# A change to a kernel

A Trainium2 kernel in raw Bass. Each change is traced through the code before it is run; then its result is given, and at the end why.

## The inputs

From the reference program:

~~~python
kernel_name = 'mk_flamingo_gated_d2_seqx_r8_944c7f'
~~~

The reference program's inputs, by name, type and shape:

~~~text
x: float32 [4, 256, 256]
ctx_2048: float32 [4, 256, 256]
mask_BxS2_ik0: int32 [4, 256]
g_xattn: float32 [2]
g_ffn: float32 [2]
L0_xattn_Wq: float32 [256, 256]
L0_xattn_bq: float32 [256]
L0_xattn_Wk: float32 [256, 256]
L0_xattn_bk: float32 [256]
L0_xattn_Wv: float32 [256, 256]
L0_xattn_bv: float32 [256]
L0_xattn_Wo: float32 [256, 256]
L0_xattn_bo: float32 [256]
L0_xattn_ln_gamma: float32 [256]
L0_xattn_ln_beta: float32 [256]
L0_xattn_residual_scale: float32 []
L0_ffn_W1: float32 [7, 256, 256]
L0_ffn_Wg: float32 [7, 256, 256]
L0_ffn_W2: float32 [7, 256, 256]
L0_ffn_Ws1: float32 [256, 256]
L0_ffn_Wsg: float32 [256, 256]
L0_ffn_Ws2: float32 [256, 256]
L0_ffn_gate_w: float32 [256, 7]
L0_ffn_gate_b: float32 [7]
L0_ffn_biases: float32 [7]
L1_xattn_Wi: float32 [768, 16]
L1_xattn_bi: float32 [16]
L1_xattn_Wf: float32 [768, 16]
L1_xattn_bf: float32 [16]
L1_xattn_ln_scale: float32 [256]
L1_ffn_w_gate: float32 [1024, 256]
L1_ffn_w_up: float32 [1024, 256]
L1_ffn_w_down: float32 [256, 1024]
~~~

## The kernel

This version passes the check below. Parts that the changes do not touch are left out, as marked.

~~~python
from contextlib import ExitStack
import numpy as np
import concourse.bass as bass
from concourse import mybir
P = 128
F32, F32R, BF16, U32, I32, F8 = (mybir.dt.float32, mybir.dt.float32r, mybir.dt.bfloat16, mybir.dt.uint32, mybir.dt.int32,
                                 mybir.dt.float8e4)
ALU = mybir.AluOpType
ACT = mybir.ActivationFunctionType
AX = mybir.AxisListType
K_TERM = (0, 0, 0, 1, 1, 1, 2, 2)
Q_TERM = (0, 1, 2, 0, 1, 2, 0, 1)
# ... lines 13 to 15 left out
ROOT_SEED, ROOT_C, ROOT_K = 0x5F370000, 2.989, 0.503195
# ... lines 17 to 19 left out
    def add(self, instruction):
        instruction.then_inc(self.sem, 1)
        self.n += 1
        return self.n
    def wait(self, n=None):
        self.engine.wait_ge(self.sem, self.n if n is None else n)
# ... lines 26 to 31 left out
def turned_by(*what):
    return 1 + max(TURNS.index(t) for t in what)
# ... lines 34 to 39 left out
tanh_steps = lambda w: sum(v // 2 not in SILU_STEPS for v in range(w + 1))
PE_WORK = dict(gate=1, up=1, out=1, score=1, values=1, cell_score=1, cell_values=1, gate_up=1, down=1)
def weave(main, side, keep=False):
    work = [sum(PE_WORK.get(name, 0) for name, _ in (m if isinstance(m, list) else [m])) for m in main]
    out, done, passed = [], 0, 0
    for m, w in zip(main, work):
        out.append(m)
        passed += w
        upto = len(side) * passed // (sum(work) or 1)
        out += side[done:upto]
        done = max(done, upto)
    out += side[done:]
# ... lines 52 to 54 left out
def step_order(NX):
    st = lambda name, *ix: [(name, i) for i in (ix or (0,))]
    plan = st("key_masks") + st("ln_in", 0) + st("turn", 0, 1, 2) + st("bias_turn") + st("project", 0) + st("turn", 3)
    plan += st("ln_out", 0) + st("project", 2) + st("turn", 4, 5) + st("mask_turn") + st("project", 1)
# ... lines 59 to 75 left out
    plan += st("ln_out", 1) + flat(attention(1)) + st("v_project", 1) + st("tanh")
# ... lines 77 to 81 left out
    plan += st("delta_in", 0) + second[0] + st("delta_out", 0) + second[1] + second[2] + st("ln_in", 2) + second[3] + st("ln_out", 2)
    plan += st("xt", 0) + second[4] + st("route", 0)
    def expert(k, mx=None):
        now = st("gate", 2 * k) + st("up", 2 * k)
        if SPLIT_FROM < k + 1 < 2 * NX:
            now += st("w_split", k + 1)
        if k:
            now += st("out", 2 * k - 2)
        if mx is not None and mx < 12:
            now += st("mx_quantise", mx)
# ... lines 92 to 101 left out
    plan += st("w_split", 3) + st("x_split", 0)
    chain = st("delta_in", 1) + st("delta_out", 1) + st("ln_in", 3) + st("ln_out", 3)
    plan += weave(expert(3, 0) + expert(4, 1) + expert(5, 2), chain)
    plan += weave(expert(6, 3), st("xt", 1) + st("route", 1)) + st("x_split", 1) + expert(7, 4)
    def cells(g, first=0, more=()):
        units = []
        for j in range(8):
# ... lines 109 to 114 left out
            if g > first:
                if j == 2:
                    u = st("cell_values", g - 1) + u + st("cell_values_copy", g - 1)
                if j == 5:
                    u = st("turn3", g - 1) + u + st("cell_normalise", g - 1)
            units.append(u + (more[j] if j < len(more) else []))
        return units
    def cells_end(g):
        return [st("cell_values", g) + st("cell_values_copy", g), st("turn3", g) + st("cell_normalise", g)]
    def prepare(n):
        return st("ln_in", 4 + n) + st("ln_out", 4 + n) + st("xt", 2 + n) + st("q_high", 2 * n, 2 * n + 1) \
            + st("gate_rows", n) + st("q_split", 2 * n) + st("gate_math", n) + st("q_split", 2 * n + 1)
    def finish(b):
        return [st("cell_in", b), st("cell_mid", b), st("cell_out", b), st("ln_in", 6 + b), st("ln_out", 6 + b)]
# ... lines 129 to 135 left out
    plan += st("out", 30, 31) + st("accumulate", 30, 31) + st("quantise", 0)
    line = [(2, 0), (3, 1), (4, 2), (5, None), (6, 3), (7, 4), (8, None), (9, 5), (10, 6), (11, 7)]
    def stage_d(j):
# ... lines 139 to 147 left out
        return [now("last", 4, True) + early, part(0), part(1) + late, now("quantise", 0) + now("down", 3, True)]
    ready = prepare(1)
    plan += ready[:2] + st("q_turn", 0) + st("quantise", 1) + flat(stage_d(0)[:3]) + ready[2:] + st("q_turn", 1) + flat(stage_d(0)[3:]) + st("turn_gates", 1)
# ... lines 151 to 158 left out
def flamingo_layers(nc, a, out):
    B, S, D = a["x"].shape
    NT = B * S // P
    KC = D // P
    H = 16
    HD = D // H
# ... lines 165 to 168 left out
    HALF = 512
    NH = B * S // HALF
    TH = HALF // P
    VS = HD + 1
    LN_EPS, CELL_EPS = 1e-5, 1e-6
    with ExitStack() as ctx_:
# ... lines 175 to 182 left out
        x = sb("x", [P, NT, D])
        ctx = sb("ctx", [P, NT, D])
        ctxT = sb("ctxT", [P, KC, NT * P])
        xnT = sb("xnT", [P, KC, NT * P])
        tok = sb("tok", [P, NT, D])
        wT = sb("wT", [P, 4, KC, D])
# ... lines 189 to 193 left out
        wexp = sb("wexp", [P, WR, 3, KC, D])
# ... lines 195 to 208 left out
        wdT = sb("wdT", [P, NI // P, D], BF16)
# ... lines 210 to 226 left out
        arows = sb("arows", [P, 4, D])
        bv, bo, lng, lnb = (arows[:, q, :] for q in range(4))
        lsc = sb("lsc", [P, D])
# ... lines 230 to 245 left out
        mv = sb("mv", [P, NT, 2])
        ve = sb("ve", [P, 8, TH])
        ri = sb("ri", [P, 8, TH])
        ru = sb("ru", [P, 2, TH])
        dve_ = sb("dve_", [P, 2, TH])
        dri = sb("dri", [P, 2, TH])
        lg = sb("lg", [P, 8, TH, NE])
        lgs = sb("lgs", [P, 6, TH])
        cmp_ = sb("cmp_", [P, 2, TH, NE, NE])
# ... lines 255 to 260 left out
        hst = lambda q, b: hstat[:, q, b, :]
# ... lines 262 to 269 left out
        q_batch = {0: 0, 1: 1, 5: 2, 8: 3}.get
        q_tile = {2: 0, 3: 1, 4: 2, 6: 3, 7: 4, 9: 5, 10: 6, 11: 7}.get
        NQ = NT + B
        q_wide = lambda k: 2 * D if q_tile(k) is None else NI
        def q_source(k):
            if q_tile(k) is not None:
                return inter[:, q_tile(k) % 2, :]
            return tok[:, 2 * q_batch(k):2 * q_batch(k) + 2, :].rearrange("p t d -> p (t d)")
        dexp_slot = lambda w: dexp[:, w % 2, :] if w < 32 or w % 4 < 2 else silu_sb[:, w % 2, 0:384]
        probs_r = sb_rounded("probs_r", [P, 2, HC, 2 * S], "probs")
        tok_r = sb_rounded("tok_r", [P, NT, D], "tok")
        parts_r = sb_rounded("parts_r", [P, KC, HALF], "parts")
        xnT_r = sb_rounded("xnT_r", [P, KC, NT * P], "xnT")
        wexp_r = sb_rounded("wexp_r", [P, WR, 3, KC, D], "wexp")
        w_high = [probs_r[:, q, :, 384:512] for q in range(2)]
        x_high = [tok_r[:, TH * n:TH * n + TH, :].rearrange("p i d -> p (i d)").rearrange("p (c t) -> p c t", c=KC)
                  for n in range(2)]
        x_low = [parts_r[:, :, :], xnT_r[:, :, HALF:2 * HALF]]
        bank = ctx_.enter_context(nc.psum_tensor("bank", [P, 8, 512], F32))
        part_dram = nc.dram_tensor("part_dram", (2, 4, 3, P, HALF), BF16, kind="Internal").ap()
        names = """ctx_loaded0 ctx_loaded1 x_loaded0 x_loaded1 qkb_loaded mask_loaded bv_loaded small_loaded late_loaded router_loaded gate_loaded
            idf_made idb_made vones_made consts_made gscaled tanh_done x_beta
            mask_copied later_made small_turned bias_placed mask_placed
            turned evacuated projected kmask_made key_rows0 key_rows1 query_rows0 query_rows1 v_projected v_placed
            normed xt_turned xt_evacuated ck_stored cq_stored
            scores_done exp_done clamp_done pv_done pv_copied t1_done ctx_normed t2_done t2_copied
            wo_done wo_biased
# ... lines 297 to 303 stand in the diff
        names += [f"{n}_loaded{i}" for n in ("wg", "w2") for i in range(WR)]
        names += [f"{n}_stacked{u}" for n in "kq" for u in range(4)]
        s = {n: sem(n) for n in names}
        block = ctx_.enter_context(nc.Block())
        tiles = lambda ap: ap.rearrange("b s d -> (b s) d").rearrange("(i p) d -> p i d", p=P)
        rows = lambda ap: ap.rearrange("(c p) d -> p c d", p=P)
        x_dram, ctx_dram, out_dram = tiles(a["x"]), tiles(a["ctx_2048"]), tiles(out)
        def stack_load(eng, dst, slot, which, unit, terms, signal):
            for g in range(8):
                src = part_dram[which, unit, terms[g]].rearrange("(j r) t -> r j t", r=16)
                eng.dma_start(dst[16 * g:16 * g + 16, slot, :, :], src).then_inc(signal, 16)
        def load_weight(eng, w):
            eng.dma_start(wraw[:, w, :, :], rows(a["L0_xattn_" + W_NAMES[w]])).then_inc(s[f"w_loaded{w}"], 16)
        def store_parts(eng, which, u, signal, count):
            eng.dma_start(part_dram[which, u].rearrange("a p t -> p a t"), parts[:, u, :, :]).then_inc(s[signal], 16)
            eng.wait_ge(s[signal], 16 * count)
        def score_probs(u):
            g, jj = u // 4, u % 4
            heads = probs[:, g % 2, :, :].rearrange("p (r a) t -> p a r t", a=2)
            return heads[:, jj % 2, 2 * (jj // 2):2 * (jj // 2) + 2, :]
        def group(g):
            return g // 4, g // 2 % 2, 2 * (g // 4) + g % 2, (g % 2) * S
        def cell_group(g):
            return g // 4, g % 2, g // 2, (g // 2 % 2) * S, 2 * (g // 4) + g % 2
        small_loads = [
            (rs[:, :], a["L0_xattn_residual_scale"].partition_broadcast(P)),
            (gates[:, 0:2], a["g_xattn"].partition_broadcast(P)), (gates[:, 2:4], a["g_ffn"].partition_broadcast(P)),
            (lng[:, :], a["L0_xattn_ln_gamma"].partition_broadcast(P)), (lnb[:, :], a["L0_xattn_ln_beta"].partition_broadcast(P)),
            (bo[:, :], a["L0_xattn_bo"].partition_broadcast(P)), (lsc[:, :], a["L1_xattn_ln_scale"].partition_broadcast(P)),
            (gb[:, :], a["L0_ffn_gate_b"].partition_broadcast(P)), (gbias[:, :], a["L0_ffn_biases"].partition_broadcast(P)),
        ]
        NSMALL = len(small_loads)
        NK = 2 * (NE + 1)
        NMX = 12
        plan = step_order(NE + 1)
        ln_order = [i for name, i in plan if name == "ln_out"]
        project_order = [i for name, i in plan if name == "project"]
        def projected_by(u):
            return project_order.index(u) + 1
        def ln_tiles(k):
            return range(TH * (k % 2), TH * (k % 2) + TH) if k < 6 else range(2 * (k - 6), 2 * (k - 6) + 2)
        def ln_stat(ap, k):
            return ap[:, k, :] if k < 6 else ap[:, 6 + (k - 6) // 2, 2 * (k % 2):2 * (k % 2) + 2]
        def normed_by(k):
            return sum(len(ln_tiles(q)) for q in ln_order[:ln_order.index(k) + 1])
        @block.sync
        def _(sp):
            load_ctx = lambda n: sp.dma_start(ctx[:, 4 * n:4 * n + 4, :], ctx_dram[:, 4 * n:4 * n + 4, :]).then_inc(s[f"ctx_loaded{n}"], 16)
            load_ctx(0)
            load_weight(sp, 0)
            load_weight(sp, 2)
            load_ctx(1)
            sp.dma_start(bv[:, :], a["L0_xattn_bv"].partition_broadcast(P)).then_inc(s["bv_loaded"], 16)
            for dst, src in small_loads[:3]:
                sp.dma_start(dst, src, allow_slow_non_contiguous=True).then_inc(s["small_loaded"], 16)
            for dst, src in small_loads[3:]:
                sp.dma_start(dst, src, allow_slow_non_contiguous=True).then_inc(s["late_loaded"], 16)
            sp.dma_start(gw[:, :, :], rows(a["L0_ffn_gate_w"])).then_inc(s["router_loaded"], 16)
            def load_expert(k, which):
                e = k % (NE + 1)
                for j in which:
                    src = a["L0_ffn_Ws" + "1g2"[j]] if e == 0 else a["L0_ffn_W" + "1g2"[j]][e - 1]
                    signal = s[f"w2_loaded{k % WR}" if j == 2 else f"wg_loaded{k % WR}"]
                    sp.dma_start(wexp[:, k % WR, j, :, :], rows(src)).then_inc(signal, 16)
            def load_mx(i):
                if i < 8:
                    src = a["L1_ffn_w_" + ("gate" if i < 4 else "up")].rearrange("(r p) d -> p r d", p=P)[:, 2 * (i % 4):2 * (i % 4) + 2, :]
# ... lines 371 to 389 left out
            def mx_quantise(i):
# ... lines 391 to 393 left out
            def q_split(u):
                sp.wait_ge(s[f"q_split{u % 2}"], u // 2 + 1)
                store_parts(sp, 0, u, "cq_stored", u + 1)
                if u >= 2:
                    sp.wait_ge(s["qk_done"], 8 * (u + 1))
# ... lines 399 to 405 left out
            def cell_values(g):
                if g in (2, 3):
                    sp.wait_ge(s["qk_done"], 8 * (g + 1))
# ... lines 409 to 413 left out
            steps = dict(up=up, out=out, mx_quantise=mx_quantise, q_split=q_split, ln_in=ln_in,
                         cell_values=cell_values, last=last)
            for name, i in plan:
                if name in steps:
                    steps[name](i)
            sp.wait_ge(s["out_stored"], 16 * NT)
        @block.gpsimd
        def _(gp):
# ... lines 422 to 428 left out
            for j, bb in enumerate(("bk", "bq")):
# ... lines 430 to 435 left out
            blocks = lambda ap: ap.unsqueeze(2).broadcast_to([P, ap.shape[1], 32])
            def mx_quantise(i):
# ... lines 438 to 441 left out
                seq.add(gp.tensor_tensor(y, y, grid, ALU.subtract))
# ... lines 443 to 446 left out
            def quantise(k):
# ... lines 448 to 459 left out
            gp.tensor_scalar(lsc[:, :], lsc[:, :], tg[:, 1:2], 1.0, ALU.mult, ALU.mult).then_inc(s["gscaled"], 1)
            seq.wait(k)
            gp.wait_ge(s["normed"], NT)
            for i in range(TH):
                gp.tensor_tensor(x[:, i, :], x[:, i, :], lnb[:, :], ALU.add).then_inc(s["x_beta"], 1)
            for i in range(TH, NT):
# ... lines 466 to 481 left out
            for b in range(B):
                for j, nm in enumerate(("bi", "bf")):
                    gp.dma_start(bif[32 * b:32 * b + H, j:j + 1], a["L1_xattn_" + nm].rearrange("(h o) -> h o", o=1)).then_inc(s["gate_loaded"], 16)
            for j, nm in enumerate(("Wi", "Wf")):
                for r in range(3):
                    gp.dma_start(wgi[:, r, :, j, :], a["L1_xattn_" + nm][r * D:(r + 1) * D, :].rearrange("(c p) h -> p c h", p=P)).then_inc(s["gate_loaded"], 16)
            gp.wait_ge(s["evacuated"], len(TURNS))
            gp.wait_ge(s["a_done"], 2)
            for u in range(4):
# ... lines 491 to 494 left out
                seq.add(gp.tensor_tensor(rest, src, parts[:, u, 0, :], ALU.subtract))
# ... lines 496 to 498 left out
                gp.tensor_tensor(parts[:, u, 2, :], rest, parts[:, u, 1, :], ALU.subtract).then_inc(s["kl1"], 1)
# ... lines 500 to 509 left out
            for i in range(NT):
                gp.tensor_scalar(vaug[:, i, 0:H * VS].rearrange("p (h v) -> p h v", v=VS)[:, :, 0:HD],
                                 ctx[:, i, :].rearrange("p (h v) -> p h v", v=HD), 1.0, 1.0, ALU.mult, ALU.mult).then_inc(s["ctx_v_placed"], 1)
            def w_split(k):
                gp.wait_ge(s["w_high_ready"], k - SPLIT_FROM + 1)
                raw = wexp[:, k % WR, 0:2, :, :].rearrange("p j c d -> p (j c d)").rearrange("p (q o) -> p q o", o=P)
                low = wexp_r[:, k % WR, 0:2, :, :].rearrange("p j c d -> p (j c d)").rearrange("p (q o) -> p q o", o=P)
                gp.tensor_tensor(low, raw, w_high[k % 2].bitcast(F32), ALU.subtract).then_inc(s["w_low_ready"], 1)
            def x_split(n):
                gp.wait_ge(s["x_high_ready"], n + 1)
                gp.wait_ge(s["logits_done"], n + 1)
                if n == 0:
                    gp.wait_ge(s["ck_stored"], 16 * 4)
                gp.tensor_tensor(x_low[n], xnT[:, :, HALF * n:HALF * n + HALF], x_high[n].bitcast(F32),
                                 ALU.subtract).then_inc(s["x_low_ready"], 1)
            def q_split(u):
                if u % 2 == 0:
                    return
                n, c = u // 2, u % 2
                gp.wait_ge(s["qh1"], u + 1)
                seq.add(gp.tensor_tensor(mt1, xnT[:, c, HALF * n:HALF * n + HALF], parts[:, u, 0, :], ALU.subtract))
                seq.wait()
# ... lines 532 to 542 stand in the diff
        @block.tensor
        def _(pe):
            read_by = {}
            def claim(b, reader, count):
                if b in read_by:
                    pe.wait_ge(*read_by[b])
                read_by[b] = (s[reader], count)
            def warm_up():
                pe.wait_ge(s["idb_made"], 1)
                for _ in range(8):
                    pe.matmul(bank[:, 6, :].rearrange("p (q t) -> p q t", q=4), identb[:, :],
                              identb[:, :].unsqueeze(1).broadcast_to([P, 4, P]), start=True, stop=True)
            def bias_turn(_):
                pe.wait_ge(s["qkb_loaded"], 32)
                claim(7, "bias_placed", 3)
                pe.transpose(bank[:, 7, 0:2 * KC], bias_rows, identf[0:2 * KC, 0:2 * KC]).then_inc(s["small_turned"], 1)
            def mask_turn(_):
                pe.wait_ge(s["mask_copied"], 1)
                claim(7, "mask_placed", 1)
                pe.transpose(bank[:, 7, 0:NT], mask_f, identf[0:NT, 0:NT]).then_inc(s["small_turned"], 1)
            def turn(f):
# ... lines 564 to 568 left out
                if kind == "ctx":
                    n, c = at
                    pe.wait_ge(s[f"ctx_loaded{n}"], 16)
                    blocks = [ctx[:, TH * n + q, P * c:P * c + P] for q in range(4)]
                elif kind == "x":
                    n, c = at
                    pe.wait_ge(s["normed"], normed_by(n))
                    blocks = [tok[:, TH * n + q, P * c:P * c + P] for q in range(4)]
# ... lines 577 to 580 left out
                for q, blk in enumerate(blocks):
# ... lines 582 to 593 left out
            def v_project(w):
                pe.wait_ge(s["evacuated"], turned_by(("w", 2), ("ctx", w // 2, 0), ("ctx", w // 2, 1)))
                claim(4 + w % 2, "v_placed", w + 1)
                for t in range(2):
                    for k in range(KC):
                        i = 2 * w + t
                        m = pe.matmul(bank[:, 4 + w % 2, D * t:D * t + D], ctxT[:, k, P * i:P * i + P], wT[:, 2, k, :],
# ... lines 601 to 641 left out
            def turn2(g):
# ... lines 643 to 645 left out
                for tt in range(2):
                    m = pe.transpose(bank[:, 7, P * tt:P * tt + P], tok[:, 2 * b + tt, P * c:P * c + P], identf[:, :])
                m.then_inc(s["t2_done"], 1)
            def wo(w):
# ... lines 650 to 653 left out
                for t in range(2):
                    for k in range(KC):
                        i = 2 * w + t
                        m = pe.matmul(bank[:, bk, D * t:D * t + D], xnT[:, k, P * i:P * i + P], wT[:, 3, k, :],
                                      start=(k == 0), stop=(k == KC - 1))
                m.then_inc(s["wo_done"], 1)
            def xt(u):
                use, n = 1 + u // 2, u % 2
                pe.wait_ge(s["normed"], normed_by(2 * use + n))
                for c in range(KC):
                    claim(XT_BANK[u] + c, "xt_evacuated", 2 * u + c + 1)
                    for q in range(4):
                        m = pe.transpose(bank[:, XT_BANK[u] + c, P * q:P * q + P], tok[:, 4 * n + q, P * c:P * c + P], identf[:, :])
                    m.then_inc(s["xt_turned"], 1)
            def route(n):
# ... lines 669 to 671 left out
                for t in range(TH):
                    for k in range(KC):
                        i = TH * n + t
# ... lines 675 to 677 left out
            def half_hidden(w, bk, reader, count, done):
# ... lines 679 to 681 left out
                for kk in range(KC):
# ... lines 683 to 689 left out
                    for q, (lhs, rhs) in enumerate(terms):
                        mm = pe.matmul(bank[:, bk, :], lhs, rhs, start=(kk == 0 and q == 0),
                                       stop=(kk == KC - 1 and q == len(terms) - 1))
                mm.then_inc(s[done], 1)
# ... lines 694 to 704 left out
            def out(o):
# ... lines 706 to 709 left out
                for t in range(2):
                    for m in range(2):
                        col = P * (2 * pair + t)
                        mm = pe.matmul(bank[:, 2 + pair, D * t:D * t + D], hid[k % 2][m][:, col:col + P],
# ... lines 714 to 733 left out
            def turn_gates(n):
# ... lines 735 to 738 left out
                for q, row in enumerate((2, 5)):
# ... lines 740 to 743 left out
            def cell_exponent(w):
# ... lines 745 to 747 left out
                claim(bk, "d_done", 2 * (w + 1))
                pe.wait_ge(s["mb_ready"], 3 * 2 * (n + 1))
                hot = sel[:, HC * c + j:HC * c + j + 1].broadcast_to([96, P])
# ... lines 751 to 753 left out
                pe.matmul(bank[:, bk, S:384], hot, mb[:, b, P:S], start=False, stop=True,
                          skip_group_check=True).then_inc(s["e_done"], 1)
            def cell_score(w):
# ... lines 757 to 759 left out
                claim(bk, "c_done", w + 1)
# ... lines 761 to 763 left out
                pe.matmul(bank[:, bk, S:384], krep[:, slot, j, col + P:col + S], qrep[:, slot, j, col + P:col + S],
                          start=True, stop=True).then_inc(s["qk_done"], 1)
            def cell_values(g):
                _, c, b, _, _ = cell_group(g)
                pe.wait_ge(s["c_done"], 8 * (g + 1))
                if g == 0:
                    pe.wait_ge(s["ctx_v_placed"], NT)
                claim(6, "pvc_copied", g + 1)
# ... lines 772 to 780 left out
                m.then_inc(s["pvc_done"], 1)
            def turn3(g):
                pe.wait_ge(s["pvc_copied"], g + 1)
                claim(7, "h_placed", g + 1)
                turn_heads(pvs[:, g % 2, :], s["t3_done"])
            def q_turn(k):
# ... lines 787 to 790 left out
                b = q_batch(k)
# ... lines 792 to 810 left out
            def down(i):
                pe.wait_ge(s["it_copied"], i + 1)
                claim(4 + i % 2, "x_final", i + 1)
                for k in range(8):
                    m = pe.matmul(bank[:, 4 + i % 2, 0:D], itT[:, i % 2, k, :], wdT[:, k, :], start=(k == 0), stop=(k == 7))
                m.then_inc(s["dn_done"], 1)
            warm_up()
            steps = dict(bias_turn=bias_turn, mask_turn=mask_turn, turn=turn, project=project, v_project=v_project, score=score, values=values, turn1=turn1, turn2=turn2,
# ... lines 819 to 821 left out
            for name, i in plan:
                if name in steps:
                    steps[name](i)
        @block.scalar
        def _(act):
# ... lines 827 to 839 left out
            def bias_turn(_):
                act.wait_ge(s["small_turned"], 1)
                act.wait_ge(s["kmask_made"], 2)
                for parity in range(2):
                    act.activation(bkm[:, parity, :], bank[:, 7, 0:KC], ACT.Copy, scale=kmask[:, parity:parity + 1]).then_inc(s["bias_placed"], 1)
                act.activation(bqk[:, :, :].rearrange("p j c -> p (j c)"), bank[:, 7, 0:2 * KC], ACT.Copy).then_inc(s["bias_placed"], 1)
            def project(u):
# ... lines 847 to 856 left out
                for parity in range(2):
                    act.activation(krows[:, parity, c, HALF * n:HALF * n + HALF], bank[:, PROJECT_BANK[u], :], ACT.Identity,
                                   bias=bkm[:, parity, c:c + 1], scale=kmask[:, parity:parity + 1]).then_inc(s[f"key_rows{c}"], 1)
# ... lines 860 to 862 left out
            def score(u):
# ... lines 864 to 870 left out
                act.activation(score_probs(u), bank[:, bk:bk + 2, :], ACT.Exp,
                               scale=1.0 / float(np.sqrt(HD))).then_inc(s["exp_done"], 1)
            def w_split(k):
# ... lines 874 to 880 left out
            def x_split(n):
# ... lines 882 to 889 left out
            def cell_values_copy(g):
                act.wait_ge(s["pvc_done"], g + 1)
                if g >= 2:
                    act.wait_ge(s["t3_done"], g - 1)
                act.activation(pvs[:, g % 2, :], bank[:, 6, :], ACT.Copy).then_inc(s["pvc_copied"], 1)
# ... lines 895 to 906 left out
            def gate(w):
# ... lines 908 to 911 left out
                act.activation(silu_sb[:, w % 2, :], bank[:, 0, :], ACT.Silu if direct else ACT.Tanh, scale=1.0 if direct else 0.5).then_inc(s["sigmoid_done"], 1)
# ... lines 913 to 930 left out
            def gate_rows(n):
                r = slice(64 * n, 64 * n + 64)
                act.wait_ge(s["gate_z"], n + 1)
                k = seq.add(act.activation(gtmp[r, 5, :], gtmp[r, 5, :], ACT.Exp, scale=-1.0))
                seq.wait(k)
                act.activation(gtmp[r, 5, :], gtmp[r, 5, :], ACT.Ln, bias=1.0).then_inc(s["gate_abs"], 1)
            def gate_math(n):
                r = slice(64 * n, 64 * n + 64)
                act.wait_ge(s["em_in"], n + 1)
                act.activation(gtmp[r, 5, :], gtmp[r, 1, :], ACT.Exp, scale=-1.0).then_inc(s["em_out"], 1)
# ... lines 941 to 943 left out
            def cell_exponent(w):
# ... lines 945 to 947 left out
                act.wait_ge(s["e_done"], w + 1)
                act.wait_ge(s["ge_copied"], n + 1)
                if w >= 2:
                    act.wait_ge(s["c_done"], w - 1 if w < 36 else w - 3)
                row = 32 * (b % 2) + HC * c + j
                act.activation(dexp_slot(w)[:, 0:S], bank[:, bk, 0:S], ACT.Exp,
                               bias=geT[:, n, 0, 0, row:row + 1]).then_inc(s["d_done"], 1)
                act.activation(dexp_slot(w)[:, S:384], bank[:, bk, S:384], ACT.Exp,
                               bias=geT[:, n, 0, 1, row:row + 1]).then_inc(s["d_done"], 1)
            def cell_in(n):
                act.wait_ge(s["h_centred"], n + 1)
                act.activation(mt[:, n % 2, :], tok[:, 2 * n:2 * n + 2, :].rearrange("p t d -> p (t d)"), ACT.Square).then_inc(s["h_squared"], 1)
            def q_turn(k):
                act.wait_ge(s["q_turned"], k + 1)
                b = q_batch(k)
                if b is not None:
                    act.activation(xqT[:, :, S * b:S * b + S], bank[:, 6, 0:S].bitcast(BF16).rearrange("p (c t) -> p c t", c=2),
                                   ACT.Copy).then_inc(s["xqt_copied"], 1)
                    return
                i = q_tile(k)
                if i >= 2:
                    act.wait_ge(s["dn_done"], i - 1)
                act.activation(itT[:, i % 2, :, :].rearrange("p k t -> p (k t)"), bank[:, 6 + i % 2, :].bitcast(BF16),
                               ACT.Copy).then_inc(s["it_copied"], 1)
            def gate_up(y):
                act.wait_ge(s["gu_done"], y + 1)
                if y >= 2:
                    act.wait_ge(s["inter_ready"], y - 1)
                act.activation(sil2[:, y % 2, :], bank[:, 2 * (y % 2), :], ACT.Silu).then_inc(s["sil_done"], 1)
            steps = dict(turn=turn, project=project, tanh=tanh, score=score, values_copy=values_copy, turn2_copy=turn2_copy,
                         bias_turn=bias_turn, cell_values_copy=cell_values_copy, w_split=w_split, x_split=x_split, xt=xt, route=route,
                         gate=gate, mx_turn=mx_turn, q_high=q_high, gate_rows=gate_rows, gate_math=gate_math,
                         turn_gates=turn_gates, cell_exponent=cell_exponent, cell_in=cell_in, q_turn=q_turn, gate_up=gate_up)
            for name, i in plan:
                if name in steps:
                    steps[name](i)
# ... lines 984 to 990 stand in the diff
                seq.add(v.tensor_tensor(g, w, y, ALU.mult))
                seq.wait()
                seq.add(v.tensor_tensor(u, g, y, ALU.mult))
                seq.wait()
                seq.add(v.scalar_tensor_tensor(g, u, ROOT_C, g, ALU.subtract, ALU.mult))
                seq.add(v.scalar_tensor_tensor(y, u, ROOT_C, y, ALU.subtract, ALU.mult))
                seq.wait()
                seq.add(v.tensor_tensor(u, g, y, ALU.mult))
                seq.wait()
# ... lines 1000 to 1012 stand in the diff
                seq.wait(m)
                for i in tiles:
# ... lines 1015 to 1029 stand in the diff
                if u not in (1, 2, 3):
                    return
                v.wait_ge(s["bias_placed"], 3)
                v.wait_ge(s["projected"], projected_by(u))
                src = bank[:, PROJECT_BANK[u], :]
                if u % 2 == 1:
                    v.tensor_scalar(qrows[:, c, HALF * n:HALF * n + HALF], src, bqk[:, 1, c:c + 1], None,
                                    ALU.add).then_inc(s["query_rows0"], 1)
                    return
                for parity in range(2):
                    v.tensor_scalar(krows[:, parity, 1, HALF * n:HALF * n + HALF], src, bqk[:, 0, 1:2], kmask[:, parity:parity + 1],
                                    ALU.add, ALU.mult).then_inc(s["key_rows1"], 1)
            def key_masks(_):
                v.wait_ge(s["idf_made"], 1)
                strips = identf[:, :].rearrange("p (r a d) -> p a r d", a=2, d=HD)
                for parity in range(2):
                    v.tensor_reduce(kmask[:, parity:parity + 1], strips[:, parity, :, :], AX.XY, ALU.add).then_inc(s["kmask_made"], 1)
                v.wait_ge(s["kmask_made"], 2)
            def mask_turn(_):
                v.wait_ge(s["mask_loaded"], 16)
# ... lines 1050 to 1055 left out
            def v_project(w):
# ... lines 1057 to 1060 left out
                v.tensor_tensor(vaug[:, 2 * w:2 * w + 2, 0:H * VS].rearrange("p t (h v) -> p t h v", v=VS)[:, :, :, 0:HD],
                                bank[:, 4 + w % 2, :].rearrange("p (t h v) -> p t h v", t=2, v=HD),
                                bv[:, :].rearrange("p (h v) -> p h v", v=HD).unsqueeze(1).broadcast_to([P, 2, H, HD]),
# ... lines 1064 to 1080 left out
            def normalise(g):
# ... lines 1082 to 1084 left out
                k = seq.add(v.tensor_scalar(rsum[:, 0, :].rearrange("p (t h) -> p t h", t=2), t[:, :, :, HD], 1.0 + 1e-8, None, ALU.mult))
# ... lines 1086 to 1088 left out
                dst = tok[:, 2 * b:2 * b + 2, P * c:P * c + P].rearrange("p t (h v) -> p t h v", v=HD)
                v.tensor_tensor(dst, t[:, :, :, 0:HD],
                                rsum[:, 1, :].rearrange("p (t h) -> p t h", t=2).unsqueeze(3).broadcast_to([P, 2, HC, HD]),
                                ALU.mult).then_inc(s["ctx_normed"], 1)
            def wo(w):
# ... lines 1094 to 1096 left out
                v.tensor_tensor(tok[:, 2 * w:2 * w + 2, :], bank[:, 4 + w % 2, :].rearrange("p (t d) -> p t d", t=2),
                                bo[:, :].unsqueeze(1).broadcast_to([P, 2, D]), ALU.add).then_inc(s["wo_biased"], 1)
            def delta_in(n):
                i0 = TH * n
                v.wait_ge(s["wo_biased"], 2 * n + 2)
                for i in range(i0, i0 + TH):
                    seq.add(v.bn_stats(st[:, i, :], tok[:, i, :]))
                seq.wait()
                for i in range(i0, i0 + TH):
                    seq.add(v.bn_aggr(mv[:, i, :], st[:, i, :]))
                seq.wait()
                seq.add(v.tensor_scalar(dve_[:, n, :], mv[:, i0:i0 + TH, 1], rs2[:, 1:2], LN_EPS, ALU.mult, ALU.add))
                inverse_root(dri[:, n, :], dve_[:, n, :], ru[:, 0, :], ru[:, 1, :])
                seq.wait()
                seq.add(v.tensor_scalar(dri[:, n, :], dri[:, n, :], rs2[:, 0:1], None, ALU.mult))
            def delta_out(n):
                i0 = TH * n
                seq.wait()
                v.wait_ge(s["gscaled"], 2)
                v.wait_ge(s["x_beta"], i0 + TH)
                for i in range(i0, i0 + TH):
                    seq.add(v.scalar_tensor_tensor(tok[:, i, :], tok[:, i, :], mv[:, i, 0:1], lng[:, :], ALU.subtract, ALU.mult))
                seq.wait()
                for i in range(i0, i0 + TH):
                    seq.add(v.scalar_tensor_tensor(x[:, i, :], tok[:, i, :], dri[:, n, i - i0:i - i0 + 1], x[:, i, :], ALU.mult, ALU.add))
                seq.wait()
            def route(n):
                bc = lambda ap: ap.unsqueeze(2).broadcast_to([P, TH, NE])
# ... lines 1125 to 1127 left out
                v.tensor_tensor(lgt, bank[:, XT_BANK[n], 0:8 * TH].rearrange("p (t e) -> p t e", e=8)[:, :, 0:NE],
                                gb[:, :].unsqueeze(1).broadcast_to([P, TH, NE]), ALU.add).then_inc(s["logits_read"], 1)
# ... lines 1130 to 1132 left out
                v.tensor_tensor(lg[:, 0, :, :], lgt, bc(lgs[:, 0, :]), ALU.subtract).then_inc(s["rexp_in"], 1)
# ... lines 1134 to 1140 left out
                seq.add(v.tensor_tensor(lg[:, 4, :, :], lg[:, 3, :, :], gbias[:, :].unsqueeze(1).broadcast_to([P, TH, NE]), ALU.add))
                seq.wait()
                mine = lg[:, 4, :, :].unsqueeze(3).broadcast_to([P, TH, NE, NE])
                other = lg[:, 4, :, :].unsqueeze(2).broadcast_to([P, TH, NE, NE])
# ... lines 1145 to 1147 left out
                seq.add(v.tensor_tensor(cmp_[:, 1, :, :, :], cmp_[:, 1, :, :, :], later[:, :, :].unsqueeze(1).broadcast_to([P, TH, NE, NE]), ALU.mult))
# ... lines 1149 to 1163 left out
                i0 = TH * n
                seq.add(v.tensor_tensor(cw[:, i0:i0 + TH, 1:NE + 1], lg[:, 7, :, :], bc(lgs[:, 5, :]), ALU.mult))
                seq.add(v.tensor_scalar(cw[:, i0:i0 + TH, 0:1], lg[:, 6, :, 0:1], 0.0, tgh[:, :], ALU.mult, ALU.add))
# ... lines 1167 to 1180 left out
            def accumulate(o):
# ... lines 1182 to 1184 left out
                for t in range(2):
                    i = TH * n + 2 * pair + t
                    if e >= 1:
                        v.wait_ge(s["x2_acc"], TH * (k - 1) + 2 * pair + t + 1)
                    v.scalar_tensor_tensor(x[:, i, :], bank[:, 2 + pair, D * t:D * t + D], cw[:, i, e:e + 1], x[:, i, :],
                                           ALU.mult, ALU.add).then_inc(s["x2_acc"], 1)
            b3 = lambda ap: ap.rearrange("p (b e) -> p b e", e=32)
            blocks = lambda ap: ap.unsqueeze(2).broadcast_to([P, ap.shape[1], 32])
# ... lines 1193 to 1197 left out
            def mx_quantise(i):
# ... lines 1199 to 1216 left out
            def q_split(u):
# ... lines 1218 to 1221 left out
                seq.add(v.tensor_tensor(mt2, xnT[:, c, HALF * n:HALF * n + HALF], parts[:, u, 0, :], ALU.subtract))
# ... lines 1223 to 1225 left out
                v.tensor_tensor(parts[:, u, 2, :], mt2, parts[:, u, 1, :], ALU.subtract).then_inc(s["q_split0"], 1)
# ... lines 1227 to 1235 left out
            def gate_math(n):
# ... lines 1237 to 1240 left out
                seq.add(v.tensor_tensor_scan(row(3), row(4), row(5), 0.0, ALU.add, ALU.subtract))
                seq.wait()
                seq.add(v.tensor_tensor(row(2), row(1), row(3), ALU.subtract))
# ... lines 1244 to 1249 left out
                seq.add(v.scalar_tensor_tensor(row(4), row(0), -1.0, npart[r, 0, :], ALU.mult, ALU.subtract))
# ... lines 1251 to 1253 left out
                seq.add(v.tensor_tensor(npart[r, 2, :], row(4), npart[r, 1, :], ALU.subtract))
# ... lines 1255 to 1258 left out
            def cell_score(w):
                g, j = w // 8, w % 8
                v.wait_ge(s["qk_done"], w + 1)
                v.wait_ge(s["d_done"], 2 * (w + 1))
                if w == 0:
                    v.wait_ge(s["pv_done"], 8)
                if g >= 2 and j == 0:
                    v.wait_ge(s["pvc_done"], g - 1)
                v.scalar_tensor_tensor(probs[:, g % 2, j, 0:384], bank[:, cell_bank(w)[1], 0:384], 1.0 / float(np.sqrt(HD)),
                                       dexp_slot(w), ALU.mult, ALU.mult).then_inc(s["c_done"], 1)
            def cell_normalise(g):
                n, c, b, _, _ = cell_group(g)
                v.wait_ge(s["t3_done"], g + 1)
                v.wait_ge(s["ge_copied"], n + 1)
                v.wait_ge(s["xt_turned"], 4 + 2 * n + 2)
                t = bank[:, 7, :].rearrange("p (t h v) -> p t h v", t=2, v=32)
                row = 32 * (b % 2) + HC * c
                r2 = lambda q: rsum[:, q, :].rearrange("p (t h) -> p t h", t=2)
                seq.add(v.scalar_tensor_tensor(r2(0), t[:, :, :, HD], -1.0, geT[:, n, 1, :, row:row + HC], ALU.mult, ALU.max))
                seq.wait()
                seq.add(v.tensor_tensor(r2(0), t[:, :, :, HD], r2(0), ALU.max))
                seq.wait()
                seq.add(v.tensor_scalar(r2(0), r2(0), CELL_EPS, None, ALU.add))
                seq.wait()
                seq.add(v.reciprocal(rsum[:, 1, :], rsum[:, 0, :]))
                seq.wait()
                dst = tok[:, 2 * b:2 * b + 2, P * c:P * c + P].rearrange("p t (h v) -> p t h v", v=HD)
                v.tensor_tensor(dst, t[:, :, :, 0:HD], r2(1).unsqueeze(3).broadcast_to([P, 2, HC, HD]), ALU.mult).then_inc(s["h_placed"], 1)
            def cell_in(b):
                v.wait_ge(s["h_placed"], 2 * (b + 1))
# ... lines 1289 to 1317 stand in the diff
                    v.wait_ge(s["mx_quant"], NMX)
                if k >= 2:
                    v.wait_ge(s["q_ready"], k - 1)
                block_top(src, mam[:, 0:wide // 32], row(0))
                seq.add(v.tensor_scalar(row(1), row(0), 2.0 ** -120, None, ALU.max))
                seq.wait()
                seq.add(v.tensor_scalar(row(2).bitcast(I32), row(1).bitcast(I32), -1.0, float(0x7F000000 - (4 << 23)),
                                        ALU.mult, ALU.add))
                seq.add(v.tensor_scalar(row(3), row(1), 16.0, None, ALU.mult))
                seq.wait()
                seq.add(v.tensor_tensor(b3(q_tmp[:, 0:wide]), b3(src), blocks(row(2)), ALU.mult))
                seq.wait()
                lim = 7.5 / 64
                v.tensor_scalar(q8[:, b, 0:wide], q_tmp[:, 0:wide], lim, -lim, ALU.min, ALU.max, saturate=False).then_inc(s["q_rounded"], 1)
                if k == NQ - 1:
                    v.wait_ge(s["q_rounded"], k + 1)
                    v.wait_ge(s["q_turned"], k - 1)
                    v.tensor_tensor(b3(q_out[:, b, :]), b3(q8[:, b, :]), blocks(bl[:, b, 3, :]), ALU.mult).then_inc(s["last_q_ready"], 1)
            def product(y):
                i, hf = y // 2, y % 2
                v.wait_ge(s["sil_done"], y + 1)
                v.tensor_tensor(inter[:, i % 2, 512 * hf:512 * hf + 512], bank[:, 2 * hf + 1, :], sil2[:, hf, :],
                                ALU.mult).then_inc(s["inter_ready"], 1)
            def last(i):
                v.wait_ge(s["dn_done"], i + 1)
                v.scalar_tensor_tensor(x[:, i, :], bank[:, 4 + i % 2, 0:D], tg[:, 3:4], x[:, i, :], ALU.mult, ALU.add).then_inc(s["x_final"], 1)
            steps = dict(key_masks=key_masks, mask_turn=mask_turn, ln_in=ln_in, ln_out=ln_out, project=project, v_project=v_project, tanh=tanh, score=score,
# ... lines 1345 to 1351 stand in the diff
                    steps[name](i)
_INS = ['x', 'ctx_2048', 'mask_BxS2_ik0', 'g_xattn', 'g_ffn', 'L0_xattn_Wq', 'L0_xattn_bq', 'L0_xattn_Wk', 'L0_xattn_bk',
        'L0_xattn_Wv', 'L0_xattn_bv', 'L0_xattn_Wo', 'L0_xattn_bo', 'L0_xattn_ln_gamma', 'L0_xattn_ln_beta',
        'L0_xattn_residual_scale', 'L0_ffn_W1', 'L0_ffn_Wg', 'L0_ffn_W2', 'L0_ffn_Ws1', 'L0_ffn_Wsg', 'L0_ffn_Ws2',
        'L0_ffn_gate_w', 'L0_ffn_gate_b', 'L0_ffn_biases', 'L1_xattn_Wi', 'L1_xattn_bi', 'L1_xattn_Wf', 'L1_xattn_bf',
        'L1_xattn_ln_scale', 'L1_ffn_w_gate', 'L1_ffn_w_up', 'L1_ffn_w_down']
def kernel(**inputs):
    import concourse.bacc as bacc
    from concourse.bass_utils import run_bass_kernel_spmd
    nc = bacc.Bacc("TRN2", target_bir_lowering=False, num_devices=1)
    arrays, aps = {}, {}
    for name in _INS:
        arr = np.ascontiguousarray(inputs[name])
        if arr.ndim == 0:
            arr = arr.reshape(1)
        arrays["in_" + name] = arr
        aps[name] = nc.dram_tensor("in_" + name, arr.shape, mybir.dt.from_np(arr.dtype), kind="ExternalInput").ap()
    out = nc.dram_tensor("out_x", arrays["in_x"].shape, F32, kind="ExternalOutput").ap()
    flamingo_layers(nc, aps, out)
    return run_bass_kernel_spmd(nc, [arrays], core_ids=[0]).results[0]["out_x"]
~~~

## The check

Each version is built for the chip and then run in the instruction-level simulator with its race detector on. The run must end, and the outputs must be finite and agree with the reference within bounds. A version can fail by a data race, a semaphore race, a deadlock, NaN or inf, wrong values, a read of memory that it has not written, or a refusal by the build. The simulator fills memory that was never written with NaN and refuses most reads of bytes that still belong to an earlier tile.

## Change 1, to the kernel above

~~~diff
--- before.py
+++ after.py
@@ -297,7 +297,7 @@
             logits_done logits_read rexp_in rexp_out a_done b_done w_high_ready w_low_ready x_high_ready x_low_ready sigmoid_done silu_ready h_ready o_done x2_acc
             mx_quant mx_turned mx_evac kl1 qh1 q_split0 q_split1 ctx_v_placed
             gates_done gate_z gate_abs gate_rows_ready em_in em_out ge_turned ge_copied mb_ready
-            e_done d_done qk_done c_done pvc_done pvc_copied t3_done h_placed h_centred h_squared h_scaled
+            e_done d_done qk_done c_done pvc_done pvc_copied t3_done h_placed h_mean h_centred h_squared h_scaled h_root h_added x_root x_normed
             mx_scaled q_rounded q_ready last_q_ready q_turned xqt_copied gu_done sil_done inter_ready it_copied dn_done x_final out_stored
             v_seq a_seq g_seq""".split()
         names += [f"w_loaded{i}" for i in range(4)] + [f"mx_loaded{i}" for i in range(2)]
@@ -532,11 +532,31 @@
                 seq.add(gp.tensor_scalar(parts[:, u, 1, :], mt1, 1.0, 1.0, ALU.mult, ALU.mult))
                 seq.wait()
                 gp.tensor_tensor(parts[:, u, 2, :], mt1, parts[:, u, 1, :], ALU.subtract).then_inc(s["q_split1"], 1)
-            def cell_in(n):
-                gp.wait_ge(s["h_squared"], n + 1)
-                h = tok[:, 2 * n:2 * n + 2, :]
-                gp.tensor_tensor(h, h, lsc[:, :].unsqueeze(1).broadcast_to([P, 2, D]), ALU.mult).then_inc(s["h_scaled"], 1)
-            steps = dict(w_split=w_split, x_split=x_split, mx_quantise=mx_quantise, q_split=q_split, cell_in=cell_in, quantise=quantise)
+            state = lambda b: tok[:, 2 * b:2 * b + 2, :]
+            heads = lambda b: state(b).rearrange("p t (h v) -> p (t h) v", v=HD)
+            def cell_in(b):
+                gp.wait_ge(s["h_mean"], b + 1)
+                gp.tensor_tensor(heads(b), heads(b), hst(1, b).unsqueeze(2).broadcast_to([P, 32, HD]),
+                                 ALU.subtract).then_inc(s["h_centred"], 1)
+            def cell_mid(b):
+                gp.wait_ge(s["h_squared"], b + 1)
+                gp.tensor_tensor(state(b), state(b), lsc[:, :].unsqueeze(1).broadcast_to([P, 2, D]), ALU.mult).then_inc(s["h_scaled"], 1)
+            def cell_out(b):
+                gp.wait_ge(s["h_root"], b + 1)
+                gp.wait_ge(s["h_scaled"], b + 1)
+                seq.add(gp.tensor_tensor(heads(b), heads(b), hst(4, b).unsqueeze(2).broadcast_to([P, 32, HD]), ALU.mult))
+                seq.wait()
+                xb = x[:, 2 * b:2 * b + 2, :]
+                gp.tensor_tensor(xb, xb, state(b), ALU.add).then_inc(s["h_added"], 1)
+            def ln_out(k):
+                if k < 6:
+                    return
+                gp.wait_ge(s["x_root"], k - 5)
+                for q, i in enumerate(ln_tiles(k)):
+                    m = gp.tensor_scalar(tok[:, i, :], x[:, i, :], mv[:, i, 0:1], ln_stat(ri, k)[:, q:q + 1], ALU.subtract, ALU.mult)
+                m.then_inc(s["x_normed"], 1)
+            steps = dict(w_split=w_split, x_split=x_split, mx_quantise=mx_quantise, q_split=q_split, cell_in=cell_in, cell_mid=cell_mid,
+                         cell_out=cell_out, ln_out=ln_out, quantise=quantise)
             for name, i in plan:
                 if name in steps:
                     steps[name](i)
@@ -984,7 +1004,7 @@
         @block.vector
         def _(v):
             seq = Count(v, s["v_seq"])
-            def inverse_root(y, w, u, g):
+            def inverse_root(y, w, u, g, done=None):
                 seq.wait()
                 seq.add(v.tensor_scalar(y.bitcast(I32), w.bitcast(I32), -0.5, float(ROOT_SEED), ALU.mult, ALU.add))
                 seq.wait()
@@ -1000,13 +1020,16 @@
                 seq.add(v.scalar_tensor_tensor(g, u, 10.0 / (3.0 * ROOT_K ** 2), u, ALU.subtract, ALU.mult))
                 seq.add(v.tensor_scalar(y, y, -0.375 * ROOT_K ** 5, None, ALU.mult))
                 seq.wait()
-                seq.add(v.scalar_tensor_tensor(y, g, 5.0 / ROOT_K ** 4, y, ALU.add, ALU.mult))
+                m = v.scalar_tensor_tensor(y, g, 5.0 / ROOT_K ** 4, y, ALU.add, ALU.mult)
+                m.then_inc(s[done], 1) if done else seq.add(m)
             def ln_in(k):
                 use, n = k // 2, k % 2
                 if use == 0:
                     v.wait_ge(s[f"x_loaded{n}"], 16)
                 elif use == 2:
                     v.wait_ge(s["x2_acc"], TH * (NE + 1) * (n + 1))
+                elif use >= 3:
+                    v.wait_ge(s["h_added"], k - 5)
                 tiles = ln_tiles(k)
                 for i in tiles:
                     m = seq.add(v.bn_stats(st[:, i, :], x[:, i, :]))
@@ -1015,15 +1038,18 @@
                     m = seq.add(v.bn_aggr(mv[:, i, :], st[:, i, :]))
                 seq.wait(m)
                 seq.add(v.tensor_scalar(ln_stat(ve, k), mv[:, tiles.start:tiles.stop, 1], LN_EPS, None, ALU.add))
-                inverse_root(ln_stat(ri, k), ln_stat(ve, k), ru[:, 0, 0:len(tiles)], ru[:, 1, 0:len(tiles)])
+                inverse_root(ln_stat(ri, k), ln_stat(ve, k), ru[:, 0, 0:len(tiles)], ru[:, 1, 0:len(tiles)],
+                             "x_root" if k >= 6 else None)
             def ln_out(k):
                 use, n = k // 2, k % 2
+                if use >= 3:
+                    return
                 if use == 2:
                     v.wait_ge(s["xt_turned"], 2 * n + 2)
-                scale = ln_stat(ri, k)
-                seq.wait()
-                for q, i in enumerate(ln_tiles(k)):
-                    v.tensor_scalar(tok[:, i, :], x[:, i, :], mv[:, i, 0:1], scale[:, q:q + 1], ALU.subtract,
+                i0 = TH * n
+                seq.wait()
+                for i in ln_tiles(k):
+                    v.tensor_scalar(tok[:, i, :], x[:, i, :], mv[:, i, 0:1], ri[:, k, i - i0:i - i0 + 1], ALU.subtract,
                                     ALU.mult).then_inc(s["normed"], 1)
             def project(u):
                 n, c = u // 4, u // 2 % 2
@@ -1289,29 +1315,18 @@
                 h3 = tok[:, 2 * b:2 * b + 2, :].rearrange("p t (h v) -> p (t h) v", v=HD)
                 seq.add(v.tensor_reduce(hst(0, b), h3, AX.X, ALU.add))
                 seq.wait()
-                seq.add(v.tensor_scalar(hst(1, b), hst(0, b), 1.0 / HD, None, ALU.mult))
-                seq.wait()
-                v.tensor_tensor(h3, h3, hst(1, b).unsqueeze(2).broadcast_to([P, 32, HD]), ALU.subtract).then_inc(s["h_centred"], 1)
+                v.tensor_scalar(hst(1, b), hst(0, b), 1.0 / HD, None, ALU.mult).then_inc(s["h_mean"], 1)
             def cell_mid(b):
                 v.wait_ge(s["h_squared"], b + 1)
                 seq.add(v.tensor_reduce(hst(2, b), mt[:, b % 2, :].rearrange("p (h v) -> p h v", v=HD), AX.X, ALU.add))
                 seq.wait()
                 seq.add(v.tensor_scalar(hst(3, b), hst(2, b), 1.0 / HD, CELL_EPS, ALU.mult, ALU.add))
-                inverse_root(hst(4, b), hst(3, b), hst(5, b), hst(0, b))
-            def cell_out(b):
-                v.wait_ge(s["h_scaled"], b + 1)
-                seq.wait()
-                h = tok[:, 2 * b:2 * b + 2, :]
-                h3 = h.rearrange("p t (h v) -> p (t h) v", v=HD)
-                seq.add(v.tensor_tensor(h3, h3, hst(4, b).unsqueeze(2).broadcast_to([P, 32, HD]), ALU.mult))
-                seq.wait()
-                seq.add(v.tensor_tensor(x[:, 2 * b:2 * b + 2, :], x[:, 2 * b:2 * b + 2, :], h, ALU.add))
-                seq.wait()
+                inverse_root(hst(4, b), hst(3, b), hst(5, b), hst(0, b), "h_root")
             def quantise(k):
                 src, b, wide = q_source(k), k % 2, q_wide(k)
                 row = lambda q: bl[:, b, q, 0:wide // 32]
                 if q_tile(k) is None:
-                    v.wait_ge(s["normed"], normed_by(6 + q_batch(k)))
+                    v.wait_ge(s["x_normed"], q_batch(k) + 1)
                 else:
                     v.wait_ge(s["inter_ready"], 2 * (q_tile(k) + 1))
                 if k == 0:
@@ -1345,7 +1360,7 @@
                          normalise=normalise, wo=wo, delta_in=delta_in,
                          delta_out=delta_out, route=route, up=up, accumulate=accumulate, mx_quantise=mx_quantise, mx_grids=mx_grids,
                          q_split=q_split, gate_rows=gate_rows, gate_math=gate_math, cell_score=cell_score,
-                         cell_normalise=cell_normalise, cell_in=cell_in, cell_mid=cell_mid, cell_out=cell_out,
+                         cell_normalise=cell_normalise, cell_in=cell_in, cell_mid=cell_mid,
                          quantise=quantise, product=product, last=last)
             for name, i in plan:
                 if name in steps:
~~~

### Trace

1. The hunks in order.
- Names: adds semaphores h_mean, h_root, h_added, x_root, x_normed.
- GpSimd block: cell_in now subtracts the mean (h_centred), the old cell_in becomes cell_mid (h_scaled), cell_out scales and adds to x (h_added), ln_out normalises for k >= 6 (x_normed). Buffers tok, x, hst(1), hst(4), mv, ri, lsc.
- inverse_root: optional `done`, whose increment replaces the `seq` one on the final instruction.
- Vector ln_in: for use >= 3 waits h_added; for k >= 6 signals x_root.
- Vector ln_out: returns for use >= 3; other k index `ri[:, k, i - i0:i - i0 + 1]`.
- Vector cell_in ends at h_mean, cell_mid signals h_root, cell_out is deleted, quantise waits x_normed.
- Step table: drops cell_out.

2. Names. Each new name is in the `names` string, which `s = {n: sem(n) for n in names}` turns into semaphores. Each has one incrementing engine: h_mean, h_root, x_root on vector; h_added, x_normed on GpSimd. The printed names plus the generated ones stay under the 256 on the core, of which some are reserved, and `gp` already has a `seq`, as `seq.add(gp.tensor_tensor(...))` in q_split shows.

3. Cell chain for b = 0. Vector waits h_placed >= 2, reduces tok tiles 0,1 into hst(0,0), waits on seq, writes hst(1,0) with h_mean = 1. GpSimd waits h_mean >= 1 and subtracts in place. Could vector still be reading tok? No: its reduce was waited for before the h_mean instruction issued. h_centred = 1 releases ACT, whose Square reads tok into mt[:,0] and gives h_squared = 1. GpSimd cell_mid waits h_squared >= 1, so the in-place multiply by lsc follows both its own subtraction and ACT's read. Vector cell_mid waits for the same value and touches only mt and hst, so its concurrency with the multiply is harmless.

4. Is hst(0,b) overwritten as scratch `g` while the h_mean instruction still reads it? That instruction left the seq count. Vector cell_mid first waits h_squared >= b+1, which follows h_centred, which follows h_mean. The read is finished.

5. cell_out, b = 0. GpSimd waits h_root >= 1 (hst(4,0) final) and h_scaled >= 1 (its own multiply landed). It scales, `seq.wait()`, then adds state into x tiles 0,1 with h_added = 1. Earlier x users include vector accumulate, covered by `x2_acc` waited for in ln_in(4), and vector ln_out(4), which reads x. The latter's increment is normed; xt on PE waits for normed, and cell_normalise waits xt_turned before h_placed. Thus vector passed those completions before h_root. For b = 3 the values are 4 throughout, with n = 1 and the same argument through ln_in(5) and ln_out(5).

6. ln_in(6): waits h_added >= 1, `k - 5` = 1; ln_in(9) waits 4. bn_stats reads x after the add. mv is written, waited for by `seq.wait(m)`. The ri slice for k = 6 is `ri[:, 6, 0:2]`, for 7 `ri[:, 6, 2:4]`, for 8 `ri[:, 7, 0:2]`, for 9 `ri[:, 7, 2:4]`: disjoint, two columns each, matching two tiles. x_root rises only on the final multiply, so GpSimd sees finished mv and ri.

7. Scratch after an uncounted final instruction: it reads g = ru[:,1]. Is ru rewritten too soon by the next inverse_root? Before that root, the next ln_in runs bn_stats, bn_aggr and the epsilon add, each waited for through seq on the same strictly FIFO vector queue; the Trainium skill (the page on PSUM) says the VectorE queue is strict FIFO. Those increments come from instructions behind the old read on that queue, so the read has been consumed. In cell_mid the scratch hst(5,b), hst(0,b) is per b and is not reused.

8. GpSimd ln_out(6): waits x_root >= 1, runs two tensor_scalars, tiles 0 and 1, and only the second increments x_normed. Can quantise read tile 0 early? The Trainium skill's page on GPSIMD says consecutive Pool instructions are no barrier between cores, but each core starts N+1 only after finishing its share of N, and an instruction completes only when all eight cores are done with writes drained. So completion of the second implies the first landed in every partition. Reads of x follow the add through h_added and x_root; overwriting tok follows cell_out's read of tok along the same path.

9. Operands on GpSimd: fp32 SBUF tensors, one broadcast [P,32,HD], two [P,1] fp32 scalars in tensor_scalar. None is PSUM. The (t h) merge is legal since H·HD = D = 256 and tok is contiguous; vector used the same view.

10. Lost normed increments: for k >= 6 normed stops rising. Printed waits on it: GpSimd `NT`; PE turn with n in 0,1; xt with `2 * use + n` at most 5; quantise, now changed to x_normed. None demands the tiles of k >= 6. The PE q_turn wait lines and GpSimd quantise's body are left out and stay undecided.

11. quantise values: q_batch gives 0, 1, 2, 3 for k = 0, 1, 5, 8, so waits are 1 to 4, and ln_out(6..9) supplies 4. The last writer of x, `last(i)`, waits dn_done, which descends from q_turn and quantise of that batch, hence after GpSimd's read of x.

12. mt reuse: ACT's Square for b = 2 writes mt[:,0], read by vector cell_mid(0). Vector's h_mean(2) comes after that reduce was waited for, GpSimd's h_centred after h_mean, so ACT is ordered after it.

13. Deadlock: every engine walks the same `plan`. finish lists cell_in, cell_mid, cell_out, ln_in, ln_out. Inside cell_in the order is vector, GpSimd, ACT; cell_mid on GpSimd needs only ACT's cell_in; cell_out needs both cell_mids; ln_in needs cell_out; ln_out needs ln_in. No wait points at a later step. The new GpSimd waits can delay its quantise or q_split work, but vector's waits on those are for earlier steps or for the same step's forward flow.

14. ln_out for k <= 5: k = 3 has n = 1, i0 = 4, tiles 4..7, columns 0..3 of ri[:,3]. ln_stat gave the same bytes. `inverse_root` with done None still counts, so `seq.wait()` covers the scale.

15. Weighing: arithmetic is unchanged apart from the engine. The riskiest access is quantise's read of tile 2b after only the second tensor_scalar signalled; it is closed by `m.then_inc(s["x_normed"], 1)` on an in-order-per-core engine. No printed line yields a fault, so the forecast is a pass, with the hidden q_turn and quantise lines as residue.

Verdict before the run: it passes the check (chance of passing: 84 in 100).

### Result

The version deadlocked.

~~~text
DeadlockException: Deadlock detected!
simulate(): machine quiescent with 17 timeline(s) still parked — deadlock:
  core 0 I-227: parked on SemWait { wait: SyncWait { sync_type: semaphore, id: 169, ant_name: Some("q_split0"), wait_mode: sem_ge_imm, wait_value: Some(2), wait_reg: None }, receive_overhead_ns: 0 }
  core 0 I-2563: parked on SemWait { wait: SyncWait { sync_type: semaphore, id: 133, ant_name: Some("normed"), wait_mode: sem_ge_imm, wait_value: Some(28), wait_reg: None }, receive_overhead_ns: 12 }
  core 0 I-3823: parked on SemWait { wait: SyncWait { sync_type: semaphore, id: 134, ant_name: Some("xt_turned"), wait_mode: sem_ge_imm, wait_value: Some(7), wait_reg: None }, receive_overhead_ns: 8 }
  core 0 I-538: parked on SemWait { wait: SyncWait { sync_type: semaphore, id: 168, ant_name: Some("qh1"), wait_mode: sem_ge_imm, wait_value: Some(4), wait_reg: None }, receive_overhead_ns: 35 }
  core 0 I-5445: parked on SemWait { wait: SyncWait { sync_type: semaphore, id: 172, ant_name: Some("gates_done"), wait_mode: sem_ge_imm, wait_value: Some(2), wait_reg: None }, receive_overhead_ns: 7 }
[cut]
~~~

## Trying a fix

The message (cut at its end) parks one waiter on normed >= 28 and another on xt_turned >= 7. normed_by sums the tiles of every ln_out in plan order. ln_out 0 to 4 give 20; the finish steps of batches 0 and 1 put ln_out 6 and 7, worth 4, before ln_out 5, worth 4. So normed_by(5) is 28, which xt(3) on PE demands. The change's `if use >= 3:` with `return` in the vector ln_out leaves only 24 normed increments. Without xt(3), xt_turned stays at 6, and the query and gate waits are likely behind it. A repair can make the target count only k below 6. The filter belongs in normed_by, since every printed computed wait uses it; the GpSimd increments stay on x_normed.

~~~diff
--- before.py
+++ after.py
@@ -346,5 +346,5 @@
             return ap[:, k, :] if k < 6 else ap[:, 6 + (k - 6) // 2, 2 * (k % 2):2 * (k % 2) + 2]
         def normed_by(k):
-            return sum(len(ln_tiles(q)) for q in ln_order[:ln_order.index(k) + 1])
+            return sum(len(ln_tiles(q)) for q in ln_order[:ln_order.index(k) + 1] if q < 6)
         @block.sync
         def _(sp):
~~~

normed_by(5) becomes 24, exactly what the vector ln_out steps for k from 0 to 5 deliver, and the targets of k from 0 to 4 are unchanged. Since vector raises normed in plan order, 24 still means that ln_out(5) is complete. The remaining risk is a left-out wait that used normed_by for k of 6 or more, which would now be too weak, or a race in the moved chain that the deadlock hid. The printed chain is ordered, so a pass is likely. Chance of passing: 88 in 100.

The patched version passed the check.

The run confirms that a target of 24 for `normed_by(5)` ends the deadlock and that no race or wrong value was hidden behind it; the patched version was not run on a chip. The patch cures the fault, adds no order and gives up no part of the change. The waits on `q_split0` and `qh1` are printed, in the `q_split` steps of SP and GpSimd. The wait on `gates_done` and the lines that raise `qh1` and `gates_done` are left out, so the exact chain from `xt(3)` to these three waits cannot be read from the print.

## Why change 1 failed

A wait for a count is met only if the increments that remain can reach it; the rule comes from the code's own arithmetic. Before the change, vector `ln_out` raised `normed` by 2 for each of k = 6 to 9 as well, so the prefix sum in `normed_by` matched what was delivered. A chip would hang too: the Trainium skill's page on debugging hangs lists unsatisfiable semaphore waits.

The trace in hindsight. Step 10 went wrong. It saw that "for k >= 6 normed stops rising", then closed with "xt with `2 * use + n` at most 5" and "None demands the tiles of k >= 6". It assumed that an argument of at most 5 gives a count of tiles of k <= 5, without evaluating `normed_by`, which sums a prefix of plan order.

The printed plan shows that order. `prepare(1)` carries `ln_out` 5, and `ready[:2]` is placed after `quantise` 0 and just before `q_turn` 0 and `quantise` 1. Vector's `quantise` needs `ln_out(6)` and `ln_out(7)` for those two, and only `q_turn` lies between `ready[:2]` and `quantise` 1. Both `ln_out` steps must therefore precede `ln_out(5)`.

Step 13's "No wait points at a later step" looked at order alone and missed a count that no step supplies. Step 15's pass rested on both.

To carry over. When increments of a shared semaphore are moved to a new one, evaluate every remaining wait value as a number, helper functions and plan order included, and compare it with the increments that are left.
